# A change to a kernel

A Trainium2 kernel in raw Bass. Each change is traced through the code before it is run; then its result is given, and at the end why.

## The inputs

The reference program's inputs, by name, type and shape:

~~~text
x: float32 [8, 256, 128]
cond_8: float32 [8, 8]
L0_cond_weight: float32 [8, 128, 128]
L0_cond_mask: float32 [128, 128]
L0_cond_bias: float32 [128]
L0_ffn_gate_w: float32 [128, 8]
L0_ffn_Wg: float32 [8, 128, 352]
L0_ffn_Wu: float32 [8, 128, 352]
L0_ffn_Wd: float32 [8, 352, 128]
L0_ffn_Sg: float32 [128, 176]
L0_ffn_Su: float32 [128, 176]
L0_ffn_Sd: float32 [176, 128]
L1_cond_skill_gate: float32 [8, 128, 512]
L1_cond_skill_up: float32 [8, 128, 512]
L1_cond_skill_down: float32 [8, 512, 128]
L1_cond_shared_gate: float32 [128, 512]
L1_cond_shared_up: float32 [128, 512]
L1_cond_shared_down: float32 [512, 128]
L1_ffn_in_proj_w: float32 [384, 128]
L1_ffn_in_proj_b: float32 [384]
L1_ffn_out_proj_w: float32 [128, 128]
L1_ffn_out_proj_b: float32 [128]
L1_ffn_ln1_g: float32 [128]
L1_ffn_ln1_b: float32 [128]
L1_ffn_ln2_g: float32 [128]
L1_ffn_ln2_b: float32 [128]
L1_ffn_wg: float32 [128, 8]
L1_ffn_w1: float32 [8, 128, 512]
L1_ffn_b1: float32 [8, 512]
L1_ffn_w2: float32 [8, 512, 128]
L1_ffn_b2: float32 [8, 128]
~~~

## The kernel

This version passes the check below. Parts that the changes do not touch are left out, as marked.

~~~python
from contextlib import ExitStack
import concourse.bass as bass
from concourse import mybir
import numpy as np
ALU = mybir.AluOpType
ACT = mybir.ActivationFunctionType
AX = mybir.AxisListType
F32 = mybir.dt.float32
F32R = mybir.dt.float32r
F16 = mybir.dt.float16
BF16 = mybir.dt.bfloat16
I32 = mybir.dt.int32
U32 = mybir.dt.uint32
P = 128
B, N, D = 8, 256, 128
T = B * N
NT = T // P
E = 8
# ... lines 19 to 21 left out
F1 = 512
C1 = F1 // P
# ... lines 24 to 29 stand in the diff
BIG = 3.0e38
EPS = 1e-5
SKILL_SCALE = 1.0 / 12.0
BLK = 4
NB = NT // BLK
CONST = {}
_at = 0
for _name, _width in (("ident", P), ("iota", P), ("before", P), ("row_before", P), ("row_same", P),
# ... lines 38 to 42 left out
def shape_constants():
    k = np.arange(P)[:, None]
    m = np.arange(P)[None, :]
    c = np.zeros((P, CONST_W), np.float32)
    def put(name, a):
        c[:, CONST[name][0]:CONST[name][1]] = a
    put("ident", k == m)
    put("iota", m + 0 * k)
    put("before", k < m)
# ... lines 52 to 58 stand in the diff
    put("ones", 1.0)
    put("eye8", np.eye(E).reshape(1, -1) + 0 * k)
    put("own_group", k // E == np.arange(G)[None, :])
    put("repeat8", (k < E) & (m % E == k))
    return c
def block_kernel(nc, xT_d, x_d, cond_d, cw_d, cmask_d, cbias_d, vecs_d, const_d, gate_d, wgu_d, wd_d,
                 sgu_d, sd_d, wexp_d, wsh_d, w1_d, w2_d, b1_d, b2_d, wqkv_d, wo_d, bqkv_d, wg_d, cols1_d, out_d):
    with ExitStack() as ctx:
        def sb(name, shape, dt=F32):
            return ctx.enter_context(nc.sbuf_tensor(name, shape, dt))
        def sem(name):
            return ctx.enter_context(nc.semaphore(name))
        bank = [ctx.enter_context(nc.psum_tensor(f"bank{i}", [P, 512], F32)) for i in range(8)]
# ... lines 72 to 75 left out
        xT = sb("xT", [P, T])
        y_bc = sb("y_bc", [P, B * E])
# ... lines 78 to 85 stand in the diff
        sd = sb("sd", [SC, 2, D])
        wk = [sb(f"wk{k}", [P, 3 * F1]) for k in range(2)]
# ... lines 88 to 91 left out
        wqkv = sb("wqkv", [P, 3 * D])
        wo = sb("wo", [P, D])
        bqkv = sb("bqkv", [P, 3])
        wg = sb("wg", [P, E])
# ... lines 96 to 99 left out
        h0r = sb("h0r", [P, NT, D])
# ... lines 101 to 151 left out
        cols1 = sb("cols1", [P, 2])
        half1 = sb("half1", [P, 2, D])
        x1t = sb("x1t", [P, 2, 2, D])
# ... lines 155 to 160 stand in the diff
        c_ge = sb("c_ge", [P, D])
# ... lines 162 to 179 stand in the diff
        nrm = batches(prod_flat[:, 0:1024])
        part = prod_flat.rearrange("p (a e d) -> p a e d", a=4, e=E // 2)
# ... lines 182 to 184 left out
        rs1 = sb("rs1", [P, 2, BLK])
# ... lines 186 to 188 left out
        shift1 = sb("shift1", [P, 2, BLK])
        y1T = cw[:, :, :, :].rearrange("p a e d -> p (a e) d")
        lg1 = lg
# ... lines 192 to 199 left out
        sm1 = sb("sm1", [P, 6, G])
        gkT = sb("gkT", [P, P])
# ... lines 202 to 208 stand in the diff
                tiles_ctx.enter_context(nc.sbuf_tensor(name, shape, dt)) for name, shape, dt in (
                    ("wgu", [P, E * 2 * F0], F32), ("wd", [P, E, 3, D], F32), ("sgl", [SC, 2, 512], F32),
                    ("ohhi", [P, 2 * NT, SLOT_TILES], F16), ("xg", [P, 4, D], F32), ("hid", [P, 2, 3 * P], F32),
                    ("ysb", [P, 4, D], F32)))
        with ExitStack() as gemma_ctx:
# ... lines 214 to 217 left out
            x1T_hi, x1T_lo = (gemma_ctx.enter_context(nc.sbuf_tensor(f"x1T_{part}", [P, 2, N], F32R))
                              for part in ("hi", "lo"))
            hb_hi, hb_lo = (gemma_ctx.enter_context(nc.sbuf_tensor(f"hb_{part}", [P, 2, 512], F32R))
# ... lines 221 to 226 stand in the diff
        s_dve = sem("dve_chain")
        s_wb, s_h0p, s_r0p, s_h0, s_h0r, s_h0st, s_lgp = (
            sem(n) for n in ("cond_weights", "h0T_product", "h0_rows_product", "h0T_ready",
                             "h0_rows_ready", "h0_rows_stored", "logits_product"))
        s_ssu, s_sde = sem("shared_up_copied"), sem("shared_down_copied")
        s_pool = sem("pool_chain")
        s_castb, s_taken, s_pre, s_dlt, s_edl, s_onehot, s_tab, s_slots, s_pos = (
            sem(n) for n in ("constants_cast", "taken_ready", "prefix_product", "gap_ready",
                             "gap_exp", "onehots_ready", "slot_table_product", "slots_ready",
                             "positions_ready"))
        s_cd, s_ce, s_cr = sem("cond_gap_ready"), sem("cond_exp"), sem("cond_router_ready")
        s_w12p, s_w12, s_cp, s_c8, s_c2p, s_cge = (
            sem(n) for n in ("w12_product", "w12_ready", "c_product", "c_ready",
                             "c_repeat_product", "c_repeat_ready"))
        s_sgp, s_ssl, s_sact, s_sdp, s_xs = (
            sem(n) for n in ("shared_gu", "shared_silu", "shared_act", "shared_down", "xs_ready"))
        s_hpad = sem("hid_padding")
        s_xg = [sem(f"xg_in{i}") for i in range(4)]
        s_X, s_xe, s_G, s_sl, s_hm, s_H, s_he, s_D, s_ye = (
            sem(n) for n in ("xg_turned", "xgT_ready", "gu_product", "silu_ready", "hid_ready",
                             "hid_turned", "hidT_ready", "down_product", "y_ready"))
        s_yst = [sem(f"y_stored{i}") for i in range(4)]
        s_yg = [sem(f"yg_in{i}") for i in range(2)]
        s_half, s_x1, s_x1st, s_x1p, s_x1T = (
            sem(n) for n in ("x1_half", "x1_ready", "x1_stored", "x1_turned", "x1T_ready"))
        s_x1h = sem("x1_half_rows")
        s_wk = [sem(f"skill_gate_up_in{k}") for k in range(2)]
        s_wd = [sem(f"skill_down_in{k}") for k in range(2)]
        s_whi = [sem(f"gate_up_hi{k}") for k in range(3)]
        s_wlo = [sem(f"gate_up_lo{k}") for k in range(2)]
        s_dhi = [sem(f"down_hi{k}") for k in range(3)]
        s_dlo = [sem(f"down_lo{k}") for k in range(2)]
        s_lo0, s_hhi, s_hlo = sem("first_lo"), sem("gemma_hid_hi"), sem("gemma_hid_lo")
# ... lines 260 to 273 stand in the diff
                             "norm2_scaled", "last_final_ready"))
        s_l1, s_gap1, s_e1, s_oh1, s_loc, s_gk, s_gkp, s_gkT, s_bp, s_base = (
            sem(n) for n in ("moe_logits", "moe_gap", "moe_exp", "moe_onehot", "moe_location",
                             "moe_gates", "gates_turned", "gatesT_ready", "bias_product",
                             "base_ready"))
        s_x1g, s_cblk, s_ym, s_fo, s_lgc, s_part, s_psum = (
            sem(n) for n in ("x1_grouped_in", "cblk_ready", "moe_product", "final_ready",
                             "moe_logits_copied", "moe_parts_ready", "moe_parts_summed"))
        s_fsta = sem("out_stored_by_scalar")
        s_fst = [sem(f"out_stored{i}") for i in range(2)]
        group = lambda ap, g: ap[:, P * g:P * g + P]
        block = ctx.enter_context(nc.Block())
        def store_out(engine, batches_of_groups, members, stored):
            for q in batches_of_groups:
                if q < NB - 1:
                    engine.wait_ge(s_fo, q + 1)
                for j in members:
# ... lines 291 to 293 left out
                    engine.dma_start(out_d[:, GN * g:GN * g + GN, :], fin[:, q % 2, j, :]).then_inc(stored[q % 2], 16)
# ... lines 295 to 371 left out
        def _(pool):
            nc.gpsimd.memset(hid[:], 0.0).then_inc(s_hpad, 1)
            pool.wait_ge(s_const, 16)
            nc.gpsimd.tensor_copy(before_b[:], K("before")).then_inc(s_castb, 1)
            nc.gpsimd.tensor_copy(ones_b[:], K("ones")).then_inc(s_castb, 1)
            nc.gpsimd.tensor_copy(ident_b[:], K("ident")).then_inc(s_castb, 1)
            nc.gpsimd.tensor_copy(mask_b[:], K("mask").unsqueeze(1).broadcast_to([P, H, P])).then_inc(s_castb, 1)
# ... lines 379 to 415 left out
            def split_lo(b, k, which, hi, lo, hi_ready, lo_ready):
                pool.wait_ge(hi_ready[k], b + 1)
                nc.gpsimd.tensor_tensor(lo[k][:], wk[k][:, which], hi[k][:].bitcast(F32), ALU.subtract).then_inc(lo_ready[k], 1)
# ... lines 419 to 422 left out
            for b in range(1, B):
                split_lo(b, 1, slice(0, 2 * F1), w_hi, w_lo, s_whi, s_wlo)
                for k in range(2):
                    split_lo(b, k, slice(2 * F1, 3 * F1), d_hi, d_lo, s_dhi, s_dlo)
                if b + 2 < B:
                    gather_results(b + 2)
                for g in range((b - 1) * G // (B - 1), b * G // (B - 1)):
# ... lines 430 to 435 stand in the diff
            def link(ins):
                chain[0] += 1
                ins.then_inc(s_pool, 1)
                pool.wait_ge(s_pool, chain[0])
            def newton_steps(q):
                w, z, v = rs1[:, q % 2], newton[:, q % 2], var_e[:, q % 2]
# ... lines 442 to 446 left out
            def rows(vec):
                return vec.unsqueeze(1).broadcast_to([P, BLK, D])
            def scale_and_shift(q):
# ... lines 450 to 455 stand in the diff
                if q == 0:
                    pool.wait_ge(s_x1g, 16 * B)
                    nc.gpsimd.tensor_tensor(x1g[:], x1g[:], n2_bc.unsqueeze(1).broadcast_to([P, G, D]), ALU.add).then_inc(s_xb, 1)
# ... lines 459 to 477 left out
        def _(act):
            act.wait_ge(s_cond, 80)
            for blk in range(NB):
                act.wait_ge(s_h0p, blk + 1)
                nc.scalar.activation(h0T[:, 512 * blk:512 * blk + 512], bank[blk % 2][:], ACT.Identity,
                                     bias=cbias[:]).then_inc(s_h0, 1)
# ... lines 484 to 530 left out
            def x1T_copy(b, par):
                act.wait_ge(s_x1p, b + 1)
                nc.scalar.activation(x1T_hi[:, par], bank[6 + par][:, 0:N], ACT.Copy).then_inc(s_x1T, 1)
            def split_hi(b, k, raw, first=False):
# ... lines 535 to 537 left out
                nc.scalar.activation(w_hi[k][:], raw[:, 0:2 * F1], ACT.Copy).then_inc(s_whi[k], 1)
            def gelu(b, hh, ring):
# ... lines 540 to 542 left out
                nc.scalar.activation(gl[:, hh % 2], bank[hh % 2][:], ACT.Gelu_apprx_tanh).then_inc(s_gl, 1)
            def z_copy(b):
# ... lines 545 to 550 stand in the diff
                    act.wait_ge(s_dn, b * 6 - 6 + 2 * (k + 1))
                nc.scalar.activation(d_hi[k][:], raw[:, 2 * F1:], ACT.Copy).then_inc(s_dhi[k], 1)
            def hid_hi(b, hh, ring):
                act.wait_ge(s_m1, b * 6 + (hh + 1))
                if ring:
                    act.wait_ge(s_dn, b * 6 + (hh - 1))
                nc.scalar.activation(hb_hi[:, hh % 2], hb[:, hh % 2], ACT.Copy).then_inc(s_hhi, 1)
            def act_row(b, par, first=False, last=False):
                for hh in range(6):
                    if hh == 2 and not first:
                        z_copy(b - 1)
                    if hh > 0:
                        hid_hi(b, hh - 1, not (first and hh <= 2))
                    elif not first:
                        hid_hi(b - 1, 5, True)
                    gelu(b, hh, not (first and hh < 2))
                    if hh < 2 and not first:
# ... lines 568 to 573 stand in the diff
                        split_hi(b + 1, 1, wk[1])
            act.wait_ge(s_D, SLOT_TILES)
            for k, raw in enumerate((*wk, wsh)):
                split_hi(0, k, raw, first=True)
                split_down_hi(0, k, raw, first=True)
            nc.scalar.activation(warm[:], cbias[:], ACT.Gelu_apprx_tanh)
            act.wait_ge(s_w12p, 1)
            for i in range(2):
                nc.scalar.activation(W12[:, 512 * i:512 * i + 512], bank[2 + i][:], ACT.Copy).then_inc(s_w12, 1)
            x1T_copy(0, 0)
            act.wait_ge(s_c2p, 1)
            nc.scalar.activation(c_ge[:], bank[5][:, 0:P], ACT.Copy).then_inc(s_cge, 1)
            act_row(0, 0, first=True)
            act_row(1, 1)
            with act.Fori(1, B // 2 - 1) as bp:
                for u in range(2):
                    act_row(bp * 2 + u, u)
# ... lines 591 to 640 stand in the diff
            nc.scalar.activation(gkT[:], bank[3][:, 0:P], ACT.Copy).then_inc(s_gkT, 1)
            def normalise2(q):
# ... lines 643 to 645 left out
                for j in range(BLK):
                    nc.scalar.activation(nrm2[:, q % 2, j], macc[:, q % 2, j], ACT.Identity,
                                         bias=shift1[:, q % 2, j:j + 1], scale=rs1[:, q % 2, j:j + 1]).then_inc(s_nr2, 1)
            def base_copy(blk):
                act.wait_ge(s_bp, blk + 1)
                nc.scalar.activation(base[:, BLK * blk:BLK * blk + BLK],
                                     bank[4 + blk][:].rearrange("p (g d) -> p g d", g=BLK), ACT.Copy).then_inc(s_base, 1)
            base_copy(0)
            act.wait_ge(s_gk, 1)
            for g in range(G):
# ... lines 656 to 658 left out
                for e in range(E // 2):
                    nc.scalar.activation(part[:, g % 4, e], bank[2 * (g % 4) + 1][:, D * e:D * e + D], ACT.Copy,
                                         scale=gk[:, g, E // 2 + e:E // 2 + e + 1]).then_inc(s_part, 1)
# ... lines 662 to 671 left out
        def _(pe):
            ident = K("ident")
            mm = nc.tensor.matmul
# ... lines 675 to 680 left out
            def keep_warm(count, target, source):
                for _ in range(count):
                    mm(target[:], source[:, 0:P], source[:, 0:BLK * P], start=True, stop=True)
            mask_flat = mask_b[:].rearrange("p h k -> p (h k)")
# ... lines 685 to 855 left out
            def gemma_down(b, hh, first):
# ... lines 857 to 862 left out
                for c in range(2):
# ... lines 864 to 866 left out
                    mm(o, d_hi[k][:, a:a + P], hb_hi[:, hh % 2, n], start=(hh == 0 and c == 0), stop=False,
                       skip_group_check=True)
# ... lines 869 to 871 left out
                last.then_inc(s_dn, 1)
# ... lines 873 to 884 left out
            mm(bank[5][:, 0:D], K("repeat8")[0:E], c_e[:], start=True, stop=True).then_inc(s_c2p, 1)
            pe.wait_ge(s_w12, 2)
            pe_row(0, 0, first=True)
# ... lines 888 to 891 left out
            pe_row(B - 2, 0)
            pe_row(B - 1, 1, last=True)
# ... lines 894 to 991 stand in the diff
                   skip_group_check=True)
            pe.wait_ge(s_oh1, 1)
            flat = lambda t: t[:].rearrange("p g e -> p (g e)")
            mm(bank[2][:, 0:P], rowm["row_before"][:], flat(tsum_b), start=True, stop=False)
            mm(bank[2][:, 0:P], rowm["row_same"][:], flat(exb), start=False, stop=False)
            mm(bank[2][:, 0:P], rowm["row_same_before"][:], flat(oh1b), start=False, stop=True).then_inc(s_loc, 1)
            keep_warm(3, bank[3], mask_flat)
            pe.wait_ge(s_gk, 1)
            pe.transpose(bank[3][:, 0:P], flat(gk), ident).then_inc(s_gkp, 1)
            pe.wait_ge(s_gkT, 1)
            pe.wait_ge(s_cblk, 1)
            for blk in range(NB):
                for j in range(BLK):
                    last = mm(bank[4 + blk][:, P * j:P * j + P], gkT[:], cblk[:, BLK * blk + j], start=False, stop=True,
                              skip_group_check=True)
# ... lines 1007 to 1017 left out
        def _(dve):
            v = nc.vector
            chain = [0]
            def link(ins):
                chain[0] += 1
                ins.then_inc(s_dve, 1)
                dve.wait_ge(s_dve, chain[0])
            def row(ap, n):
                return ap.unsqueeze(1).broadcast_to([P, n, ap.shape[-1]])
            def col(ap, n=E):
                return ap.unsqueeze(2).broadcast_to([P, ap.shape[-1], n])
# ... lines 1029 to 1035 left out
            def row_stats(src, q):
                for j in range(BLK):
                    chain[0] += 1
                    v.bn_stats(st1[:, q % 2, j], src[:, q % 2, j]).then_inc(s_dve, 1)
                return chain[0]
            def row_moments(q, stats):
                dve.wait_ge(s_dve, stats)
                for j in range(BLK):
                    ins = v.bn_aggr(mv1[:, q % 2, j], st1[:, q % 2, j])
                link(ins)
                chain[0] += 1
                v.tensor_scalar(var_e[:, q % 2], mv1[:, q % 2, :, 1], EPS, None, ALU.add).then_inc(s_dve, 1)
                return chain[0]
            def first_guess(q, variances):
                dve.wait_ge(s_dve, variances)
                w = rs1[:, q % 2]
                link(v.tensor_scalar(w.bitcast(I32), var_e[:, q % 2].bitcast(I32), 1, None, ALU.logical_shift_right))
                return v.tensor_scalar(w.bitcast(I32), w.bitcast(I32), -1.0, float(0x5f3759df), ALU.mult, ALU.add)
            def moments(src, q):
                return first_guess(q, row_moments(q, row_stats(src, q)))
            def last_normalise(src, out, q):
                w, z, h = rs1[:, q % 2], newton[:, q % 2], half_var[:, q % 2]
                link(v.tensor_scalar(h, var_e[:, q % 2], -0.5, None, ALU.mult))
                for _ in range(3):
                    link(v.tensor_tensor(z, w, w, ALU.mult))
                    link(v.tensor_tensor(z, z, h, ALU.mult))
                    link(v.scalar_tensor_tensor(out=w, in0=z, scalar=1.5, in1=w, op0=ALU.add, op1=ALU.mult))
                for j in range(BLK):
                    ins = v.tensor_scalar(out[:, q % 2, j], src[:, q % 2, j], mv1[:, q % 2, j, 0:1],
                                          rs1[:, q % 2, j:j + 1], ALU.subtract, ALU.mult)
                return ins
# ... lines 1067 to 1289 left out
            for k, raw in enumerate((*wk, wsh)):
                split_lo(0, k, raw, s_lo0)
                dve.wait_ge(s_dhi[k], 1)
                v.tensor_tensor(d_lo[k][:], raw[:, 2 * F1:], d_hi[k][:].bitcast(F32), ALU.subtract).then_inc(s_lo0, 1)
# ... lines 1294 to 1298 left out
            dve_row(0, 0, 64, None, first=True)
# ... lines 1300 to 1303 left out
            dve_row(B - 2, 0, 64 * (B // 2), B - 2)
            dve_row(B - 1, 1, None, None, last=True)
# ... lines 1306 to 1371 stand in the diff
            dve.wait_ge(s_e1, 1)
            first_max(e1[:], G, sm1[:, 1], sm1[:, 2], oh1[:], Q[:])
# ... lines 1374 to 1380 left out
            dve.sem_inc(s_oh1, 1)
# ... lines 1382 to 1389 left out
            v.tensor_tensor(gk[:], oh1[:], col(sm1[:, 4]), ALU.mult).then_inc(s_gk, 1)
# ... lines 1391 to 1422 left out
            for j in range(BLK):
                v.tensor_tensor(nrg2[:, q % 2, j], nrm2[:, q % 2, j], g2_bc, ALU.mult).then_inc(s_dve, 1)
# ... lines 1425 to 1428 left out
def kernel(**a):
# ... lines 1430 to 1439 left out
    def gemma(gate, up, down):
        d = np.moveaxis(down.reshape(-1, C1, P, D), 2, 1).reshape(-1, P, C1 * D)
        return np.concatenate([gate.reshape(-1, D, F1), up.reshape(-1, D, F1), d], axis=2)
    c = {k[3:]: v for k, v in a.items() if k.startswith("L1_")}
    ins = {
        "xT": x.T,
        "x_rows": x,
        "cond": a["cond_8"],
# ... lines 1448 to 1454 stand in the diff
        "wgu": np.moveaxis(np.concatenate([a["L0_ffn_Wg"], a["L0_ffn_Wu"]], axis=2), 1, 0).reshape(D, E * 2 * F0),
        "wd": wd,
        "sgu": np.concatenate([a["L0_ffn_Sg"], a["L0_ffn_Su"]], axis=1),
# ... lines 1458 to 1480 left out
~~~

## The check

Each version is built for the chip and then run in the instruction-level simulator with its race detector on. The run must end, and the outputs must be finite and agree with the reference within bounds. A version can fail by a data race, a semaphore race, a deadlock, NaN or inf, wrong values, a read of memory that it has not written, or a refusal by the build. The simulator fills memory that was never written with NaN and refuses most reads of bytes that still belong to an earlier tile. The race detector takes semaphore waits and drains, with what follows from them, as order. Queue order serves between TensorE's matmuls and transposes, except in the row-tile case below; on another engine it does not order a compute instruction's write after an earlier compute instruction's read, whatever the distance. It also counts as data races, when nothing orders them, two engines on one PSUM bank and 32-partition quadrant, reads included; two matmuls from different row tiles of one tiling mode into one bank and quadrant; and two Pool instructions in which different Q7 cores both read or both write the same 16 partitions, the cores being counted from each operand's start partition. A wait on an engine's compute instruction covers its earlier compute instructions. Most reads of SBUF or PSUM bytes last written under another tensor's name are refused, padding included.

## Change 1, to the kernel above

~~~diff
--- before.py
+++ after.py
@@ -24,6 +24,7 @@
 C2 = 512 // P
 H, HD = 4, 32
 G, GN = 16, 16
+SUB, SN = 4, 4
 CAP = T // E
 SLOT_TILES = 2 * T // P + E - 1
 ROUNDS = -(-SLOT_TILES // 4)
@@ -52,7 +53,7 @@
     put("row_before", k // GN < m // GN)
     put("row_same", k // GN == m // GN)
     put("row_same_before", (k // GN == m // GN) & (k < m))
-    put("mask", np.where((k - m) % GN == 0, 0.0, -1.0e30))
+    put("mask", np.where((k - m) % SN == 0, 0.0, -1.0e30))
     put("token", k + P * np.arange(NT)[None, :])
     put("tile_start", P * np.arange(SLOT_TILES)[None, :] + 0 * k)
     put("restart", (np.arange(E * G)[None, :] % G != 0) + 0 * k)
@@ -78,8 +79,8 @@
         cw = sb("cw", [P, 2, E, P])
         cmask = sb("cmask", [P, P])
         cbias = sb("cbias", [P, 1])
-        vecs = sb("vecs", [P, 5, P])
-        cbias_bc, bv_bc, bo_bc, g2_bc, n2_bc = (vecs[:, i, :] for i in range(5))
+        vecs = sb("vecs", [P, 4, P])
+        cbias_bc, bo_bc, g2_bc, n2_bc = (vecs[:, i, :] for i in range(4))
         const = sb("const", [P, CONST_W])
         gate_w = sb("gate_w", [P, E])
         sgu = sb("sgu", [P, 2 * FS])
@@ -155,6 +156,7 @@
         gl = acts[:, 0:2]
         hb = acts[:, 2:4]
         zT = xT
+        zS = h0r[:].rearrange("p t d -> p (t d)")
         W12 = wbt[:].rearrange("p b d -> p (b d)")
         b1w2 = acts[:, 0:2].rearrange("p a (e d) -> p (a e) d", e=E // 2)
         c_e = sb("c_e", [E, D])
@@ -162,18 +164,16 @@
         qT = h0T
         bq_s = sb("bq_s", [P, 1])
         kz = w12in[:, :, :, :, :].rearrange("p a e c d -> p (a e c d)").rearrange(
-            "p (g h k) -> p g h k", g=G, h=H)
+            "p (g s h k) -> p g s h k", g=G, s=SUB, h=H)
         mask_b = sb("mask_b", [P, H, P], BF16)
         ident_b = sb("ident_b", [P, P], BF16)
-        nmax = sb("nmax", [P, 2, H])
-        pr = gl.rearrange("p a (h k) -> p a h k", h=H)
-        den = sb("den", [P, 2, H])
-        rden = sb("rden", [P, 2, H])
-        prT = hb
+        smax = sb("smax", [P, 2, BLK * H])
+        pr = gl.rearrange("p a (j k) -> p a j k", k=HD)
+        den = sb("den", [P, 2, BLK * H])
+        rden = sb("rden", [P, 2, BLK * H])
         vv = xs
         def batches(buffer):
             return buffer.rearrange("p (a j d) -> p a j d", a=2, j=BLK)
-        att = batches(wk[0][:, 0:1024])
         attT = wk[1][:, 0:1024].rearrange("p (a n) -> p a n", a=2)
         res = batches(wsh[:, 0:1024])
         prod_flat = prod[:].rearrange("p a e d -> p (a e d)")
@@ -202,7 +202,7 @@
         base = xs
         macc = batches(acts[:, 0:2].rearrange("p a n -> p (a n)"))
         fin = batches(acts[:, 2:4].rearrange("p a n -> p (a n)"))
-        nrm2 = att
+        nrm2 = batches(wk[0][:, 0:1024])
         nrg2 = batches(wk[1][:, 0:1024])
         with ExitStack() as tiles_ctx:
             wgu, wd, sgl, ohhi, xg, hid, ysb = (
@@ -221,6 +221,7 @@
                             for part in ("hi", "lo"))
         x1g = sb("x1g", [P, G, D])
         cblk = sb("cblk", [P, G, D])
+        pz = sb("pz", [P, 2, BLK * H, P])
         s_xT, s_cond, s_const, s_gate, s_sh, s_exp0, s_fold, s_wsh, s_attw = (
             sem(n) for n in ("xT_in", "cond_in", "const_in", "gate_in", "shared_in", "experts_in",
                              "fold_in", "gemma_shared_in", "attention_in"))
@@ -260,14 +261,14 @@
         s_x1lo, s_b1w2, s_words = sem("x1T_lo_ready"), sem("b1_w2_terms"), sem("expert_words")
         s_gu1, s_gl, s_m1, s_dn, s_z = (
             sem(n) for n in ("gemma_gu", "gelu_ready", "gemma_hid", "gemma_down", "z_ready"))
+        s_zs = sem("z_by_subgroup")
         s_kz0, s_bq, s_qkp, s_qk, s_kk, s_ka = (
             sem(n) for n in ("kz_zeroed", "bq_scaled", "qk_product", "q_ready", "keys_ready_vector", "keys_ready_scalar"))
-        s_S, s_V, s_nm, s_vv, s_pr, s_rd, s_PT, s_pe, s_O, s_att = (
-            sem(n) for n in ("scores_product", "v_product", "score_max", "v_ready", "probs_ready",
-                             "rden_ready", "probs_turned", "probsT_ready", "o_product", "att_ready"))
-        s_AT, s_ae, s_Y, s_res, s_YT, s_yT = (
-            sem(n) for n in ("att_turned", "attT_ready", "proj_product", "residual_ready",
-                             "y1_turned", "y1T_ready"))
+        s_S, s_V, s_shift, s_vv, s_exp, s_rd, s_pn, s_pz0, s_pz, s_O = (
+            sem(n) for n in ("scores_product", "v_product", "scores_shifted", "v_ready", "probs_exp",
+                             "rden_ready", "probs_scaled", "probs_blocks_zeroed", "probs_turned", "o_product"))
+        s_ae, s_Y, s_res, s_YT, s_yT = (
+            sem(n) for n in ("attT_ready", "proj_product", "residual_ready", "y1_turned", "y1T_ready"))
         s_seed, s_rs1, s_nr1, s_nr1v, s_xb, s_acc, s_seed2, s_rs2, s_nr2, s_fov = (
             sem(n) for n in ("norm1_seed", "norm1_scale_ready", "norm1_scaled", "norm1_last_scaled",
                              "x1_plus_bias", "moe_accumulated", "norm2_seed", "norm2_scale_ready",
@@ -430,6 +431,8 @@
                     nc.gpsimd.memset(kz[:, g], 0.0).then_inc(s_kz0, 1)
             pool.wait_ge(s_cge, 1)
             pool.wait_ge(s_dn, 6 * B)
+            for par in range(2):
+                nc.gpsimd.memset(pz[:, par], 0.0).then_inc(s_pz0, 1)
             nc.gpsimd.tensor_tensor(cblk[:], c_ge[:].unsqueeze(1).broadcast_to([P, G, D]),
                                     K("own_group").unsqueeze(2).broadcast_to([P, G, D]), ALU.mult).then_inc(s_cblk, 1)
             chain = [0]
@@ -450,6 +453,11 @@
                 newton_steps(q)
                 link(nc.gpsimd.tensor_tensor(shift1[:, q % 2], mv1[:, q % 2, :, 0], rs1[:, q % 2], ALU.mult))
                 return nc.gpsimd.tensor_scalar(shift1[:, q % 2], shift1[:, q % 2], -1.0, None, ALU.mult)
+            for blk in range(NB):
+                pool.wait_ge(s_rd, blk + 1)
+                t = pr[:, blk % 2]
+                nc.gpsimd.tensor_tensor(t, t, rden[:, blk % 2].unsqueeze(2).broadcast_to([P, BLK * H, HD]),
+                                        ALU.mult).then_inc(s_pn, 1)
             for q in range(NB - 1):
                 pool.wait_ge(s_seed, q + 1)
                 scale_and_shift(q).then_inc(s_rs1, 1)
@@ -545,6 +553,13 @@
                 act.wait_ge(s_dn, b * 6 + 6)
                 nc.scalar.activation(zT[:].rearrange("p (g l n) -> p g l n", g=G, l=B)[:, :, bass.ds(b, 1), :].rearrange("p g a n -> p g (a n)"),
                                      bank[4][:, 0:N].rearrange("p (g n) -> p g n", g=G), ACT.Copy).then_inc(s_z, 1)
+            def subgroup_columns(b):
+                return zS.rearrange("p (t l n) -> p t l n", t=G * SUB, l=B)[:, :, bass.ds(b, 1), :].rearrange("p t a n -> p t (a n)")
+            def z_regroup(b):
+                act.wait_ge(s_z, b + 1)
+                rows_of_b = zT[:].rearrange("p (g l n) -> p g l n", g=G, l=B)[:, :, bass.ds(b, 1), :].rearrange("p g a n -> p g (a n)")
+                nc.scalar.activation(subgroup_columns(b).rearrange("p (g s) n -> p g s n", s=SUB),
+                                     rows_of_b.rearrange("p g (s n) -> p g s n", s=SUB), ACT.Copy).then_inc(s_zs, 1)
             def split_down_hi(b, k, raw, first=False):
                 act.wait_ge(s_wd[k] if k < 2 else s_wsh, 16 * b + 16)
                 if not first:
@@ -568,6 +583,8 @@
                         split_down_hi(b, hh, wk[hh])
                     if hh == 3 and not last:
                         split_hi(b + 1, 0, wk[0])
+                    if hh == 3 and not first:
+                        z_regroup(b - 1)
                     if hh == 4 and not last:
                         x1T_copy(b + 1, 1 - par)
                     if hh == 5 and not last:
@@ -591,50 +608,67 @@
             act_row(B - 2, 0)
             act_row(B - 1, 1, last=True)
             hid_hi(B - 1, 5, True)
+            act.wait_ge(s_dn, 6 * B)
+            nc.scalar.activation(subgroup_columns(B - 1), bank[4][:, 0:N].rearrange("p (t n) -> p t n", n=SN),
+                                 ACT.Copy).then_inc(s_zs, 1)
             z_copy(B - 1)
             act.wait_ge(s_attw, 80)
             act.wait_ge(s_bq, 1)
-            for blk in range(NB):
+            def qkv_out(blk):
+                c = slice(512 * blk, 512 * blk + 512)
                 act.wait_ge(s_qkp, blk + 1)
-                nc.scalar.activation(qT[:, 512 * blk:512 * blk + 512], bank[2 * (blk % 2)][:], ACT.Identity,
+                nc.scalar.activation(qT[:, c], bank[2 * (blk % 2)][:], ACT.Identity,
                                      bias=bq_s[:], scale=HD ** -0.5).then_inc(s_qk, 1)
                 act.wait_ge(s_kz0, G)
                 for h in range(2):
                     a = HD * h
                     nc.scalar.activation(
-                        kz[a:a + HD, BLK * blk:BLK * blk + BLK, h, :],
-                        bank[2 * (blk % 2) + 1][a:a + HD, :].rearrange("p (g k) -> p g k", g=BLK),
+                        kz[a:a + HD, BLK * blk:BLK * blk + BLK, :, h, :].rearrange("p g s k -> p (g s) k"),
+                        bank[2 * (blk % 2) + 1][a:a + HD, :].rearrange("p (t k) -> p t k", k=HD),
                         ACT.Identity, bias=bqkv[a:a + HD, 1:2]).then_inc(s_ka, 1)
-            for i in range(G + 10):
-                if i < G:
-                    act.wait_ge(s_nm, i + 1)
-                    if i >= 2:
-                        act.wait_ge(s_PT, i - 1)
-                        act.wait_ge(s_rd, i - 1)
-                    for h in range(H):
-                        nc.scalar.activation(pr[:, i % 2, h], bank[i % 2][:, P * h:P * h + P], ACT.Exp,
-                                             bias=nmax[:, i % 2, h:h + 1],
-                                             accum_out=den[:, i % 2, h:h + 1]).then_inc(s_pr, 1)
-                if i % BLK == 2 and i >= 6 and (i - 6) // BLK < NB:
-                    q = (i - 6) // BLK
-                    act.wait_ge(s_AT, q + 1)
-                    if q >= 2:
-                        act.wait_ge(s_Y, q - 1)
-                    nc.scalar.activation(attT[:, q % 2], bank[5][:], ACT.Copy).then_inc(s_ae, 1)
-                if i % BLK == 3 and i >= 11:
-                    q = (i - 11) // BLK
-                    if q < NB - 1:
-                        act.wait_ge(s_rs1, q + 1)
-                    if q >= 2:
-                        act.wait_ge(s_YT, q - 1)
-                    for j in range(BLK if q < NB - 1 else 0):
-                        nc.scalar.activation(nrm[:, q % 2, j], res[:, q % 2, j], ACT.Identity,
-                                             bias=shift1[:, q % 2, j:j + 1], scale=rs1[:, q % 2, j:j + 1]).then_inc(s_nr1, 1)
-                if i % BLK == 0 and i >= 12:
-                    q = (i - 12) // BLK
-                    act.wait_ge(s_YT, q + 1)
-                    nc.scalar.activation(y1T[:, BLK * q:BLK * q + BLK], bank[7][:].rearrange("p (g k) -> p g k", g=BLK),
-                                         ACT.Identity, bias=cols1[:, 1:2], scale=cols1[:, 0:1]).then_inc(s_yT, 1)
+                act.wait_ge(s_V, blk + 1)
+                nc.scalar.activation(vv[:, BLK * blk:BLK * blk + BLK],
+                                     bank[5 - blk % 2][:].rearrange("p (t d) -> p t d", t=BLK), ACT.Copy).then_inc(s_vv, 1)
+            def exponent(blk):
+                act.wait_ge(s_shift, blk + 1)
+                t = pr[:, blk % 2].rearrange("p j k -> p (j k)")
+                nc.scalar.activation(t, t, ACT.Exp).then_inc(s_exp, 1)
+            def values_out(blk):
+                act.wait_ge(s_O, blk + 1)
+                if blk >= 2:
+                    act.wait_ge(s_Y, blk - 1)
+                nc.scalar.activation(attT[:, blk % 2], bank[2 + blk % 2][:], ACT.Identity,
+                                     bias=bqkv[:, 2:3]).then_inc(s_ae, 1)
+            def normalise1(q):
+                act.wait_ge(s_rs1, q + 1)
+                if q >= 2:
+                    act.wait_ge(s_YT, q - 1)
+                for j in range(BLK):
+                    nc.scalar.activation(nrm[:, q % 2, j], res[:, q % 2, j], ACT.Identity,
+                                         bias=shift1[:, q % 2, j:j + 1], scale=rs1[:, q % 2, j:j + 1]).then_inc(s_nr1, 1)
+            def y1T_out(q):
+                act.wait_ge(s_YT, q + 1)
+                nc.scalar.activation(y1T[:, BLK * q:BLK * q + BLK], bank[6 + q % 2][:].rearrange("p (g k) -> p g k", g=BLK),
+                                     ACT.Identity, bias=cols1[:, 1:2], scale=cols1[:, 0:1]).then_inc(s_yT, 1)
+            qkv_out(0)
+            qkv_out(1)
+            exponent(0)
+            qkv_out(2)
+            exponent(1)
+            qkv_out(3)
+            values_out(0)
+            exponent(2)
+            values_out(1)
+            exponent(3)
+            normalise1(0)
+            values_out(2)
+            y1T_out(0)
+            normalise1(1)
+            values_out(3)
+            y1T_out(1)
+            normalise1(2)
+            y1T_out(2)
+            y1T_out(3)
             act.wait_ge(s_gap1, 1)
             nc.scalar.activation(e1[:], t8[:], ACT.Exp).then_inc(s_e1, 1)
             act.wait_ge(s_gkp, 1)
@@ -894,98 +928,119 @@
             gemma_down(B - 1, 4, False)
             gemma_down(B - 1, 5, False)
             pe.wait_ge(s_attw, 80)
-            pe.wait_ge(s_z, B)
-            for blk in range(NB):
+            pe.wait_ge(s_zs, B)
+            def qkv(blk):
                 if blk >= 2:
                     pe.wait_ge(s_qk, blk - 1)
+                    pe.wait_ge(s_ka, 2 * (blk - 1))
                     pe.wait_ge(s_kk, 2 * (blk - 1))
-                    pe.wait_ge(s_ka, 2 * (blk - 1))
                     pe.wait_ge(s_vv, blk - 1)
                 for i in range(2):
-                    last = mm(bank[2 * (blk % 2) + i][:], wqkv[:, D * i:D * i + D], zT[:, 512 * blk:512 * blk + 512],
+                    last = mm(bank[2 * (blk % 2) + i][:], wqkv[:, D * i:D * i + D], zS[:, 512 * blk:512 * blk + 512],
                               start=True, stop=True)
                 last.then_inc(s_qkp, 1)
+                if blk == 1:
+                    pe.wait_ge(s_z, B)
                 for j in range(BLK):
-                    last = mm(bank[4 + blk % 2][:, P * j:P * j + P], group(zT, BLK * blk + j), wqkv[:, 2 * D:3 * D],
+                    last = mm(bank[5 - blk % 2][:, P * j:P * j + P], group(zS, BLK * blk + j), wqkv[:, 2 * D:3 * D],
                               start=True, stop=True)
                 last.then_inc(s_V, 1)
-            pe.wait_ge(s_qk, NB)
-            pe.wait_ge(s_kk, 2 * NB)
-            pe.wait_ge(s_ka, 2 * NB)
-            pe.wait_ge(s_vv, NB)
-            for i in range(G + 10):
-                g = i
-                if g < G:
-                    if g >= 2:
-                        pe.wait_ge(s_pr, H * (g - 1))
-                    mm(bank[g % 2][:], group(qT, g), kz[:, g].rearrange("p h k -> p (h k)"), start=True, stop=False)
-                    mm(bank[g % 2][:], ident_b[:], mask_b[:].rearrange("p h k -> p (h k)"),
-                       start=False, stop=True).then_inc(s_S, 1)
-                g = i - 1
-                if 0 <= g < G:
-                    pe.wait_ge(s_pr, H * (g + 1))
-                    if g >= 2:
-                        pe.wait_ge(s_pe, g - 1)
+            score_bank = [bank[i] for i in (6, 7, 0, 1)]
+            def scores(blk):
+                pe.wait_ge(s_qk, blk + 1)
+                pe.wait_ge(s_ka, 2 * (blk + 1))
+                pe.wait_ge(s_kk, 2 * (blk + 1))
+                if blk == 2:
+                    pe.wait_ge(s_qk, NB - 1)
+                mm(score_bank[blk][:], ident_b[:], mask_flat, start=True, stop=False, skip_group_check=True)
+                for j in range(BLK):
+                    g = BLK * blk + j
+                    for s in range(SUB):
+                        a = HD * s
+                        last = mm(score_bank[blk][a:a + HD, P * j:P * j + P], qT[:, P * g + a:P * g + a + HD],
+                                  kz[:, g, s].rearrange("p h k -> p (h k)"), start=False, stop=True, skip_group_check=True)
+                last.then_inc(s_S, 1)
+            def by_row(ap):
+                return ap.rearrange("p (s l n) -> p l s n", s=SUB, l=B)
+            def values(blk):
+                pe.wait_ge(s_pz, SUB * (blk + 1))
+                pe.wait_ge(s_vv, blk + 1)
+                if blk < 2:
+                    pe.wait_ge(s_ka, 2 * NB)
+                    pe.wait_ge(s_kk, 2 * NB)
+                if blk >= 2:
+                    pe.wait_ge(s_ae, blk - 1)
+                for j in range(BLK):
+                    g = BLK * blk + j
                     for h in range(H):
-                        last = pe.transpose(bank[2 + g % 2][:, P * h:P * h + P], pr[:, g % 2, h], ident)
-                    last.then_inc(s_PT, 1)
-                g = i - 2
-                if 0 <= g < G:
-                    pe.wait_ge(s_pe, g + 1)
-                    if g >= 1:
-                        pe.wait_ge(s_att, g)
-                    for h in range(H):
-                        last = mm(bank[4][:, HD * h:HD * h + HD], prT[:, g % 2, P * h:P * h + P], vv[:, g, HD * h:HD * h + HD],
-                                  start=True, stop=True)
-                    last.then_inc(s_O, 1)
-                if i % BLK == 2 and i >= 6 and (i - 6) // BLK < NB:
-                    q = (i - 6) // BLK
-                    pe.wait_ge(s_att, BLK * (q + 1))
-                    if q >= 1:
-                        pe.wait_ge(s_ae, q)
-                    for j in range(BLK):
-                        last = pe.transpose(bank[5][:, P * j:P * j + P], att[:, q % 2, j], ident)
-                    last.then_inc(s_AT, 1)
-                if i % BLK == 3 and i >= 7 and (i - 7) // BLK < NB:
-                    q = (i - 7) // BLK
-                    if q >= 1:
-                        pe.wait_ge(s_res, q)
-                    for j in range(BLK):
-                        mm(bank[6][:, P * j:P * j + P], group(zT, BLK * q + j), ident, start=(j == 0), stop=False,
-                           skip_group_check=True)
-                    if q == NB - 1:
-                        keep_warm(2, bank[0], mask_flat)
-                    pe.wait_ge(s_ae, q + 1)
-                    for j in range(BLK):
-                        last = mm(bank[6][:, P * j:P * j + P], attT[:, q % 2, P * j:P * j + P], wo[:], start=False,
-                                  stop=True, skip_group_check=True)
-                    last.then_inc(s_Y, 1)
-                if i % BLK == 0 and i >= 12:
-                    q = (i - 12) // BLK
-                    if q < NB - 1:
-                        pe.wait_ge(s_nr1, BLK * (q + 1))
-                    else:
-                        keep_warm(12, bank[0], mask_flat)
-                        pe.wait_ge(s_nr1v, 1)
-                    if q >= 1:
-                        pe.wait_ge(s_lgc, q)
-                    for j in range(BLK):
-                        last = pe.transpose(bank[7][:, P * j:P * j + P], nrm[:, q % 2, j], ident)
-                    last.then_inc(s_YT, 1)
-                if i % BLK == 1 and i >= 13:
-                    q = (i - 13) // BLK
-                    if q == NB - 1:
-                        keep_warm(3, bank[0], mask_flat)
-                    pe.wait_ge(s_yT, q + 1)
-                    for g in range(BLK * q, BLK * q + BLK):
-                        last = mm(bank[7][:, E * (g % BLK):E * (g % BLK) + E], y1T[:, g], wg[:], start=True, stop=True)
-                    last.then_inc(s_l1, 1)
+                        a = HD * h
+                        last = mm(bank[2 + blk % 2][a:a + HD, P * j:P * j + P], vv[:, g, a:a + HD],
+                                  by_row(pz[:, blk % 2, H * j + h]), start=True, stop=True)
+                last.then_inc(s_O, 1)
+            def project(q):
+                if q < 2:
+                    pe.wait_ge(s_vv, NB)
+                if q >= 2:
+                    pe.wait_ge(s_res, q - 1)
+                for j in range(BLK):
+                    mm(bank[4 + q % 2][:, P * j:P * j + P], group(zT, BLK * q + j), ident, start=(j == 0), stop=False,
+                       skip_group_check=True)
+                pe.wait_ge(s_ae, q + 1)
+                for j in range(BLK):
+                    last = mm(bank[4 + q % 2][:, P * j:P * j + P], attT[:, q % 2, P * j:P * j + P], wo[:], start=False,
+                              stop=True, skip_group_check=True)
+                last.then_inc(s_Y, 1)
+            def turn_y(q):
+                if q < NB - 1:
+                    pe.wait_ge(s_nr1, BLK * (q + 1))
+                else:
+                    keep_warm(8, bank[2], mask_flat)
+                    pe.wait_ge(s_nr1v, 1)
+                if q >= 2:
+                    pe.wait_ge(s_lgc, q - 1)
+                for j in range(BLK):
+                    last = pe.transpose(bank[6 + q % 2][:, P * j:P * j + P], nrm[:, q % 2, j], ident)
+                last.then_inc(s_YT, 1)
+            def router(q):
+                if q == NB - 1:
+                    keep_warm(3, bank[2], mask_flat)
+                pe.wait_ge(s_yT, q + 1)
+                for g in range(BLK * q, BLK * q + BLK):
+                    last = mm(bank[6 + q % 2][:, E * (g % BLK):E * (g % BLK) + E], y1T[:, g], wg[:], start=True, stop=True)
+                last.then_inc(s_l1, 1)
+            qkv(0)
+            qkv(1)
+            scores(0)
+            qkv(2)
+            scores(1)
+            qkv(3)
+            scores(2)
+            scores(3)
+            values(0)
+            project(0)
+            values(1)
+            project(1)
+            turn_y(0)
+            values(2)
+            project(2)
+            router(0)
+            turn_y(1)
+            values(3)
+            project(3)
+            router(1)
+            turn_y(2)
+            router(2)
+            turn_y(3)
+            router(3)
             def moe_product(g):
                 for i in range(2):
                     last = mm(bank[2 * (g % 4) + i][:], y1T[:, g], W12[:, 512 * i:512 * i + 512], start=True, stop=True)
                 last.then_inc(s_ym, 1)
             moe_product(0)
             for g in range(G):
+                if g == 0:
+                    pe.wait_ge(s_res, NB)
+                    pe.wait_ge(s_lgc, NB - 1)
                 if g == G - BLK:
                     pe.wait_ge(s_lgc, NB)
                 mm(bank[4 + g // BLK][:, P * (g % BLK):P * (g % BLK) + P], y1T[:, g], ident, start=(g % BLK == 0), stop=False,
@@ -1306,66 +1361,75 @@
             hid_lo(B - 1, 5, True)
             dve.wait_ge(s_attw, 80)
             v.tensor_scalar(bq_s[:], bqkv[:, 0:1], HD ** -0.5, None, ALU.mult).then_inc(s_bq, 1)
-            for blk in range(NB):
+            def keys_out(blk):
                 dve.wait_ge(s_qkp, blk + 1)
                 dve.wait_ge(s_kz0, G)
                 for h in range(2, 4):
                     a = HD * h
                     v.tensor_scalar(
-                        kz[a:a + HD, BLK * blk:BLK * blk + BLK, h, :],
-                        bank[2 * (blk % 2) + 1][a:a + HD, :].rearrange("p (g k) -> p g k", g=BLK),
+                        kz[a:a + HD, BLK * blk:BLK * blk + BLK, :, h, :].rearrange("p g s k -> p (g s) k"),
+                        bank[2 * (blk % 2) + 1][a:a + HD, :].rearrange("p (t k) -> p t k", k=HD),
                         bqkv[a:a + HD, 1:2], None, ALU.add).then_inc(s_kk, 1)
-                dve.wait_ge(s_V, blk + 1)
-                v.tensor_tensor(vv[:, BLK * blk:BLK * blk + BLK], bank[4 + blk % 2][:].rearrange("p (t d) -> p t d", t=BLK),
-                                row(bv_bc, BLK), ALU.add).then_inc(s_vv, 1)
-            for i in range(G + 10):
-                g = i
-                if g < G:
-                    dve.wait_ge(s_S, g + 1)
-                    if g >= 2:
-                        dve.wait_ge(s_pr, H * (g - 1))
-                    v.tensor_reduce(nmax[:, g % 2], bank[g % 2][:].rearrange("p (h k) -> p h k", h=H), AX.X, ALU.max,
-                                    negate=True).then_inc(s_nm, 1)
-                g = i - 1
-                if 0 <= g < G:
-                    dve.wait_ge(s_pr, H * (g + 1))
-                    if g >= 2:
-                        dve.wait_ge(s_att, g - 1)
-                    v.reciprocal(rden[:, g % 2], den[:, g % 2]).then_inc(s_rd, 1)
-                    dve.wait_ge(s_PT, g + 1)
-                    if g >= 2:
-                        dve.wait_ge(s_O, g - 1)
-                    v.tensor_copy(prT[:, g % 2], bank[2 + g % 2][:]).then_inc(s_pe, 1)
-                if i % BLK == 0 and 8 <= i < G + BLK:
-                    stats = row_stats(res, (i - 8) // BLK)
-                g = i - 2
-                if 0 <= g < G:
-                    dve.wait_ge(s_O, g + 1)
-                    dve.wait_ge(s_rd, g + 1)
-                    if g >= 2 * BLK:
-                        dve.wait_ge(s_AT, g // BLK - 1)
-                    v.tensor_tensor(att[:, (g // BLK) % 2, g % BLK].rearrange("p (h d) -> p h d", h=H),
-                                    bank[4][:, 0:P].rearrange("p (h d) -> p h d", h=H),
-                                    col(rden[:, g % 2], HD), ALU.mult).then_inc(s_att, 1)
-                if i % BLK == 0 and 8 <= i < G + BLK:
-                    variances = row_moments((i - 8) // BLK, stats)
-                    first_guess((i - 8) // BLK, variances).then_inc(s_seed, 1)
-                if i % BLK == 3 and i >= 7 and (i - 7) // BLK < NB:
-                    q = (i - 7) // BLK
-                    dve.wait_ge(s_Y, q + 1)
-                    if q >= 2:
-                        dve.wait_ge(s_nr1, BLK * (q - 1))
-                    link(v.tensor_tensor(res[:, q % 2], bank[6][:].rearrange("p (g d) -> p g d", g=BLK),
-                                         row(bo_bc, BLK), ALU.add))
-                    dve.sem_inc(s_res, 1)
-                    if q == NB - 1:
-                        link(moments(res, q))
-                        last_normalise(res, nrm, q).then_inc(s_nr1v, 1)
-                if i % BLK == 1 and i >= 13:
-                    q = (i - 13) // BLK
-                    dve.wait_ge(s_l1, q + 1)
-                    v.tensor_copy(lg1[:, BLK * q:BLK * q + BLK], bank[7][:, 0:BLK * E].rearrange(
-                        "p (g e) -> p g e", g=BLK)).then_inc(s_lgc, 1)
+            score_bank = [bank[i] for i in (6, 7, 0, 1)]
+            def shift_scores(blk):
+                dve.wait_ge(s_S, blk + 1)
+                scored = score_bank[blk][:].rearrange("p (j k) -> p j k", k=HD)
+                link(v.tensor_reduce(smax[:, blk % 2], scored, AX.X, ALU.max))
+                if blk >= 2:
+                    dve.wait_ge(s_pz, SUB * (blk - 1))
+                v.tensor_tensor(pr[:, blk % 2], scored, col(smax[:, blk % 2], HD), ALU.subtract).then_inc(s_shift, 1)
+            def denominators(blk):
+                dve.wait_ge(s_exp, blk + 1)
+                link(v.tensor_reduce(den[:, blk % 2], pr[:, blk % 2], AX.X, ALU.add))
+                v.reciprocal(rden[:, blk % 2], den[:, blk % 2]).then_inc(s_rd, 1)
+            def turn_probs(blk):
+                dve.wait_ge(s_pn, blk + 1)
+                dve.wait_ge(s_pz0, 2)
+                if blk >= 2:
+                    dve.wait_ge(s_O, blk - 1)
+                for s in range(SUB):
+                    a = HD * s
+                    v.transpose(pz[a:a + HD, blk % 2, :, a:a + HD], pr[a:a + HD, blk % 2]).then_inc(s_pz, 1)
+            def residual(q):
+                dve.wait_ge(s_Y, q + 1)
+                if q >= 2:
+                    dve.wait_ge(s_nr1, BLK * (q - 1))
+                link(v.tensor_tensor(res[:, q % 2], bank[4 + q % 2][:].rearrange("p (g d) -> p g d", g=BLK),
+                                     row(bo_bc, BLK), ALU.add))
+                dve.sem_inc(s_res, 1)
+                if q < NB - 1:
+                    moments(res, q).then_inc(s_seed, 1)
+                else:
+                    link(moments(res, q))
+                    last_normalise(res, nrm, q).then_inc(s_nr1v, 1)
+            def logits_out(q):
+                dve.wait_ge(s_l1, q + 1)
+                v.tensor_copy(lg1[:, BLK * q:BLK * q + BLK], bank[6 + q % 2][:, 0:BLK * E].rearrange(
+                    "p (g e) -> p g e", g=BLK)).then_inc(s_lgc, 1)
+            keys_out(0)
+            keys_out(1)
+            shift_scores(0)
+            keys_out(2)
+            denominators(0)
+            shift_scores(1)
+            keys_out(3)
+            turn_probs(0)
+            denominators(1)
+            shift_scores(2)
+            turn_probs(1)
+            denominators(2)
+            shift_scores(3)
+            turn_probs(2)
+            denominators(3)
+            residual(0)
+            turn_probs(3)
+            residual(1)
+            residual(2)
+            logits_out(0)
+            logits_out(1)
+            residual(3)
+            logits_out(2)
+            logits_out(3)
             dve.wait_ge(s_lgc, NB)
             link(v.tensor_reduce(sm1[:, 0], lg1[:], AX.X, ALU.max))
             v.tensor_tensor(t8[:], lg1[:], col(sm1[:, 0]), ALU.subtract).then_inc(s_gap1, 1)
@@ -1448,7 +1512,7 @@
         "cw": a["L0_cond_weight"].transpose(2, 0, 1),
         "cmask": a["L0_cond_mask"].T,
         "cbias": a["L0_cond_bias"].reshape(D, 1),
-        "vecs": np.stack([a["L0_cond_bias"], c["ffn_in_proj_b"][2 * D:], c["ffn_out_proj_b"], c["ffn_ln2_g"],
+        "vecs": np.stack([a["L0_cond_bias"], c["ffn_out_proj_b"], c["ffn_ln2_g"],
                           c["ffn_ln2_b"]]),
         "consts": shape_constants(),
         "gate_w": a["L0_ffn_gate_w"],
~~~

### Trace

1. Hunks in order.
 - SUB, SN = 4, 4; the mask tests modulo SN instead of GN.
 - vecs shrinks to 4 rows and bv_bc goes; host "vecs" drops the v bias row.
 - zS is a flat view of h0r.
 - kz gains a subgroup dimension; nmax, prT and att go; smax, pr, den and rden are reshaped.
 - nrm2 is now named over wk[0] directly.
 - pz [P,2,16,128] is added.
 - Semaphores: s_zs, s_shift, s_exp, s_pn, s_pz0 and s_pz are added; s_nm, s_pr, s_PT, s_pe, s_att and s_AT go.
 - Pool: pz memsets and the rden multiply.
 - ScalarE: z_regroup, the last regroup from bank 4, qkv_out, exponent, values_out, normalise1, y1T_out.
 - TensorE: qkv, scores, values, project, turn_y, router on new banks.
 - VectorE: keys_out, shift_scores, denominators, turn_probs, residual, logits_out.

2. Shapes. In zT a group is 128 columns, (l=8, n=16). zS has t=64 subgroups of (l=8, n=4), so 32 columns each; four subgroups make one 128-column group, ordered (s, l, n). The part of kz for g is s·h·k = 4·4·32 = 512, as before with h·k = 4·128. pr[:, blk%2] is 512 floats = 16×32. vv rows lie in zS order, and the probabilities are turned per subgroup.

3. Mask. Score element (row, col) sits in bank [32s+i, 128j+32h+k]. Rows i = l·4+n and columns k = l'·4+n' may pair when n = n'. mask[k,m] is zero when (k−m)%4 == 0; with the identity, row p and column 128j+32h+k read mask[p, 32h+k], and 32s and 32h are multiples of 4. This is right.

4. Score accumulation. The mask matmul has start=True over the whole 2 KiB bank and all four quadrants, and sets the bits of every column. Each sub-matmul writes 32 partitions × 128 columns with start=False and adds. K=128 with M=32 gives column tiles at row 0, one row tile. Is that the row-tile race? No: all use all 128 rows. The mask is bf16 and the others are fp32 kinds, each pair matching.

5. Value matmul. lhsT is vv[:, g, a:a+32] (K=128 tokens, M=32), rhs is by_row(pz[:, blk%2, 4j+h]) viewed (s l n) → (l s n). The output row is the head dimension and the column is the token in zT order: l·16 + s·4 + n, as in zT's (l, n=16) with n16 = 4s+n. start=True clears bits only in quadrant h of that bank; nothing accumulates later. pz is block diagonal: pz[32s+k, ·, jh, 32s+i] = pr[32s+i, jh, k].

6. The transpose. v.transpose(pz[a:a+32, par, :, a:a+32], pr[a:a+32, par]) takes input [32, 16, 32] and output [32, 16, 32] with row step 128. The engine transposes 32×32 blocks; each 32-column block of the input goes to a 32-column block of the output. Input dims [16,32] are contiguous 512 and output runs are 32, so each block lands whole. Dtype is F32 on both sides, if acts is F32. The Trainium skill gives 32×32 blocks on VectorE; it does not say whether a 3-D pattern is taken. This is an open legality point.

7. Head bias. bv is now added after the normalised sum, since probabilities sum to 1: attT = bank + bqkv[:,2:3], head-dim partitions. bqkv is [P,3], third column v. This agrees.

8. zS overlays h0r. Its earlier readers are in the left-out layer-0 part (stored to DRAM by s_h0st, perhaps). The first z_regroup comes at act_row(1), hh==3, after s_z of the first batch. Does the store of h0r precede it? x1 likely depends on the stores through waits. ScalarE also passed s_x1p for b, so the chain likely covers it; the deciding lines are left out. Dtype is F32 by the default of sb. The name h0r is the same tensor, so no padding question.

9. z_regroup(b): waits s_z ≥ b+1, its own z_copy's completion. z_copy(b−1) runs at hh==2, so at hh==3 this is closed. Inside the Fori, b is an expression; s_z counts are absolute as for others (s_dn b*6+6). For the last row, z_regroup(B−2) runs in act_row(B−1). Batch B−1 goes straight from bank 4. So s_zs reaches 7+1 = 8 = B. Is row 0 regrouped? act_row(1) does b−1 = 0. Source and destination are 4-D: rows_of_b [P,16,16] becomes [P,16,4,4]; the destination (g s) n is [P,16,4,4]. Partition plus three dims fits. Subgroup t=4g+s, column l·4+n: right.

10. z_copy(B−1) and the last regroup both read bank 4 on ScalarE. qkv(0) writes bank 5 for V (5−0), and qkv(1) writes bank 4 after s_z ≥ B, which covers both reads as an engine wait covers earlier instructions. Banks 0 to 3: qkv(0) writes 0, 1, qkv(1) 2, 3. Did Gemma's last readers of these finish? s_zs ≥ B follows s_dn 6B, hence all hid reads of banks 0 to 3. Bank 5 holds c_ge, read at s_cge earlier on ScalarE. Banks 6, 7 hold x1T products: ScalarE's x1T copies come before, and any VectorE lo read feeds the matmuls. Closed through s_zs.

11. qkv(2) writes 0, 1, 5: waits s_qk ≥ 1, s_ka ≥ 2, s_kk ≥ 2, s_vv ≥ 1. qkv(3) likewise with 2, 4, 8-count rules. scores(0) uses 6, scores(1) 7. scores(2) uses bank 0: last readers are qT(2), where s_qk ≥ 3 is waited. scores(3) uses bank 1: readers kz(2) by s_ka ≥ 8, s_kk ≥ 8. values(0) uses bank 2: readers qT(3), with s_ka ≥ 8 following it on ScalarE; values(1) bank 3: s_kk, s_ka 8. project(0) bank 4: s_vv ≥ 4 (vv(3) used bank 5−1 = 4). project(1) bank 5. turn_y(0) bank 6: last reader shift_scores(0), long before s_nr1, ordered through s_pz. turn_y(1) bank 7 likewise. turn_y(2) waits s_lgc ≥ 1; turn_y(3) s_lgc ≥ 2.

12. keep_warm in turn_y(3) writes bank 2. values(2) wrote bank 2 and ScalarE read it in values_out(2); project(2) waits s_ae ≥ 3. Ordered. router(3) also bank 2, same.

13. moe_product(0) writes banks 0, 1, whose readers shift_scores(2) and (3) preceded. Products for g=1 go to 2, 3; bank 3's values_out(3) by s_ae ≥ 4. g=2 uses 4, 5; s_res ≥ 4 is waited at g=0. g=3 uses 6, 7... The waits on base bank 4 + g//4 at g=0: bank 4, s_res. For g=4 bank 5 closed; bank 6 at g=8 after s_lgc ≥ 3; bank 7 at g=12 after s_lgc ≥ 4.

14. So where do products 2 and 3 go, given base also accumulates in 4 to 7? moe_product's ring is 4 (g%4 → banks 0..7), so g=2 writes 4, 5, where base(0) also accumulates. The lines between are left out; the passing code has the same order, with base_copy waits unseen. Bank 6 is written by product 3, possibly before g=8's wait: s_lgc ≥ 3 is at g=0, covering bank 6's reader logits_out(2). Bank 7's reader logits_out(3) needs s_lgc ≥ 4, waited at G−BLK = 12. Does product 3 precede that? Base matmuls need bank 7 free at g=12, and products into 7 would destroy base; the loop shown is the loading of base, with products 2 and 3 presumably held until base_copy has read it. The remainder is left out.

15. Softmax buffers. pr (gl) first written by shift_scores(0) on VectorE; gl's earlier writer, ScalarE, and its readers on VectorE are done (s_m1 feeding s_dn, hence s_S). pr(2) waits s_pz ≥ 4, VectorE's own turn of pr(0); ScalarE and Pool accesses precede that. smax(2) overwrite: earlier read of smax(0) by the subtract on VectorE; link(denominators(0)) comes after and waits on a later VectorE completion, which covers it. den(2): reciprocal(0) read; link in shift_scores(1) covers. rden(2) written after Pool's read: turn_probs(0) waited s_pn ≥ 1. pz(2) overwrites pz(0): s_O ≥ 1.

16. chain counting: link increments s_dve and waits. Every link here uses a fully counted chain; the removed row_stats uses still keep theirs. Scores read of bank by tensor_reduce then subtract: both VectorE.

17. residual: moments(q) writes st1, mv1, var_e, rs1 at q%2. For q=2, waits s_nr1 ≥ 4, after ScalarE used rs1(0), and after Pool's shift. q=3 waits s_nr1 ≥ 8. residual(2) before logits_out(0): needs s_Y ≥ 3, project(2) waits s_res ≥ 1, and values(2) needs s_pz 12, done. turn_y(0) on TensorE before values(2) waits s_nr1 ≥ 4: normalise1(0) is before values_out(2) on ScalarE, needing Pool s_rs1, after Pool's four multiplies; fine.

18. Deadlock walk. Pool's multiply 3 needs denominators(3), which comes before residual(0); exponent(3) precedes normalise1(0). exponent(2) follows values_out(0), needing values(0): s_pz ≥ 4, s_vv 1, s_ka 8, all in qkv_out(3), earlier. TensorE scores(3) precedes values(0) and needs no VectorE softmax. shift_scores(2) needs s_S 3 and s_pz, its own. turn_probs(1) needs s_pn 2, exponent(1), earlier. values_out(1) needs values(1) after project(0), which needs s_ae ≥ 1 and s_vv 4. values_out(2) ← values(2) after turn_y(0) ← normalise1(0), before it. y1T_out(0) ← turn_y(0). normalise1(1) ← residual(1) ← project(1) ← s_ae 2. values_out(3) ← values(3) after router(0) (s_yT 1) and turn_y(1) (s_nr1 8): both earlier. project(3) needs s_res ≥ 2. router(1) ← y1T_out(1). turn_y(2) needs s_nr1 12 and s_lgc 1. router(2), turn_y(3) ← residual(3) ← s_Y 4 and s_nr1 8. No cycle.

19. attT overlays wk[1]; res overlays wsh; nrm overlays prod. attT's first write follows s_attw and s_dn 6B; lo splits reading wk[1] on VectorE and Pool feed the matmuls. res is the same as before.

20. pz space and bytes: 2·16·128·4 = 16,384 bytes, opened after gemma_ctx closes, beside x1g and cblk (8 KiB each), where Gemma tensors stood. Is a read of stale bytes possible? Pool memsets pz wholly before use, after s_dn 6B, when Gemma's matmuls are done. ScalarE or VectorE reading freed Gemma tensors (bitcast hi) also precede s_dn. x1g's load is unaffected. The freed area shown is 2·2·2 KiB + 2·4 KiB = 16 KiB plus left-out w_hi and the like. The total cannot be formed.

21. Pool neighbours: pz memset, cblk, then multiplies in place on pr; neighbouring blocks share no bytes. The pool chain counter is untouched. Multiply 2 follows s_rd ≥ 3. kz memsets cover the same bytes.

22. Softmax shift: unmasked maximum per row and head is subtracted; masked entries give exp(−1e30) = 0. Finite. Row max includes the own token.

23. Weighing: buffers, banks and counts close at printed lines. The riskiest new access is the blocked transpose into pz; `dve.wait_ge(s_pz0, 2)` and `dve.wait_ge(s_O, blk - 1)` order it, with its 3-D pattern unconfirmed. The zS overlay on h0r rests partly on unseen lines. The forecast is a pass.

Verdict before the run: it passes the check (chance of passing: 70 in 100).

### Result

The version passed the check. It also gave the right result on a Trainium2 chip.

## Why change 1 passed

A near version failed with a data race:

~~~text
PsumBankConflict: PSUM bank conflict (core 0): PE WRITE(bank4) and the earlier Activation READ(bank4) both use PSUM bank 4, partitions 0-31, and nothing orders them: the earlier instruction is Activation instruction #263 and engine PE is only synchronized with Activation instructions through #262.
Prior Instruction I-1632 : ACT Activation wait:S[gemma_down]>=48 out=[dt.float32@xT_set+112:[[2048, 128], [128, 16], [1, 16]]] in=[dt.float32@bank4_set:[[512, 128], [1, 256]], 0, 1, 0] func=ActivationFunctionType.Copy  update:S[z_ready]++1
[cut]
~~~

From that version to this one:

~~~diff
--- before.py
+++ after.py
@@ -629,5 +629,5 @@
                 act.wait_ge(s_V, blk + 1)
                 nc.scalar.activation(vv[:, BLK * blk:BLK * blk + BLK],
-                                     bank[4 + blk % 2][:].rearrange("p (t d) -> p t d", t=BLK), ACT.Copy).then_inc(s_vv, 1)
+                                     bank[5 - blk % 2][:].rearrange("p (t d) -> p t d", t=BLK), ACT.Copy).then_inc(s_vv, 1)
             def exponent(blk):
                 act.wait_ge(s_shift, blk + 1)
@@ -940,6 +940,8 @@
                               start=True, stop=True)
                 last.then_inc(s_qkp, 1)
+                if blk == 1:
+                    pe.wait_ge(s_z, B)
                 for j in range(BLK):
-                    last = mm(bank[4 + blk % 2][:, P * j:P * j + P], group(zS, BLK * blk + j), wqkv[:, 2 * D:3 * D],
+                    last = mm(bank[5 - blk % 2][:, P * j:P * j + P], group(zS, BLK * blk + j), wqkv[:, 2 * D:3 * D],
                               start=True, stop=True)
                 last.then_inc(s_V, 1)
@@ -977,6 +979,4 @@
                 last.then_inc(s_O, 1)
             def project(q):
-                if q == 0:
-                    pe.wait_ge(s_z, B)
                 if q < 2:
                     pe.wait_ge(s_vv, NB)
~~~

The easiest place to break was PSUM bank 4 at the hand-over from the Gemma rows to attention. ScalarE reads it twice at the end: the last regroup, which raises `s_zs`, and then `z_copy(B - 1)`, which raises `s_z`. TensorE enters on `pe.wait_ge(s_zs, B)`, which covers the first read only.

In the near version the V product of `qkv(0)` went to `bank[4 + blk % 2]`, that is bank 4, with nothing waiting for `z_copy(B - 1)`. The message names that pair: a TensorE write to bank 4 against Activation instruction #263, the read that updates `z_ready`, with TensorE synchronised only through #262, likely the regroup just before it.

Here `bank[5 - blk % 2]` sends the first V product to bank 5, and `if blk == 1:` with `pe.wait_ge(s_z, B)` stands before the first write to bank 4. ScalarE reads the same banks back in `qkv_out`. The wait also serves `project`, which reads `zT` later on the same queue.

The deciding rule is in the message: two engines on one bank and quadrant need an order. The PSUM page agrees, reporting a hardware error for a TensorE write against a ScalarE read there. The near version on a chip: not run.

The trace in hindsight. The forecast was right, and step 10 decided it: it names both bank 4 reads, bank 5 for `qkv(0)`, and `s_z ≥ B` before `qkv(1)` writes bank 4.

Step 11's "with 2, 4, 8-count rules" is false: `qkv(3)` has blk 3, so its waits are `s_qk` 2, `s_ka` 4, `s_kk` 4 and `s_vv` 2; no 8 occurs.

Step 18's "TensorE scores(3) precedes values(0) and needs no VectorE softmax" is false in its second half. `scores(3)` waits for `s_kk` 8, which `keys_out(3)` raises, and on VectorE that call stands behind `shift_scores(0)`, `denominators(0)` and `shift_scores(1)`; its `s_ka` 8 likewise comes behind `exponent(1)` on ScalarE. These need only `scores(0)` and `scores(1)`, which TensorE issues earlier, so there is still no cycle. The same step's "all in qkv_out(3)" is false too: `s_pz` 4 comes from `turn_probs(0)` on VectorE and `s_vv` 1 from `qkv_out(0)`.

Step 20's "2·2·2 KiB + 2·4 KiB = 16 KiB" is miscounted: `x1T_hi` and `x1T_lo` are `[P, 2, N]`, 2 KiB per partition each, so the freed area shown is 2·2 KiB + 2·4 KiB = 12 KiB.

The pass settles, for this build and run, the doubts on the blocked transpose pattern (step 6), the overlay on `h0r` (step 8) and space (step 20). Steps 8, 14 and 20 rested partly on left-out lines, and step 14 on a presumption about when products are issued.

To carry over. When a second read of a PSUM bank is added on one engine and the consumer waits on the earlier read's semaphore, check that the bank's next writer on another engine waits for the later read as well, or goes to another bank first.
